# A change to a kernel

A Trainium2 kernel in Tile for eight cores. Each change is traced through the code before it is run; then its result is given, and at the end why.

## The inputs

From the reference program:

~~~python
kernel_name = 'mk_perceiver_d1_seqx_r8_101271'
~~~

The reference program's inputs, by name, type and shape, before any split over the cores:

~~~text
x: bfloat16 [2, 128, 256]
ctx_2048: bfloat16 [2, 2048, 256]
L0_xattn_Wq: bfloat16 [256, 256]
L0_xattn_Wk: bfloat16 [256, 256]
L0_xattn_Wv: bfloat16 [256, 256]
L0_attn_W_qkv: bfloat16 [256, 768]
L0_attn_b_qkv: bfloat16 [768]
L0_attn_W_out: bfloat16 [256, 256]
L0_attn_b_out: bfloat16 [256]
L0_ffn_gate_w: bfloat16 [64, 256]
L0_ffn_w_gate_up: bfloat16 [64, 352, 256]
L0_ffn_w_down: bfloat16 [64, 256, 176]
L0_ffn_ws_gate_up: bfloat16 [704, 256]
L0_ffn_ws_down: bfloat16 [256, 352]
~~~

## The kernel

This version passes the check below.

~~~python
import math
import concourse.bass as bass
from concourse import mybir
from concourse.bass import MemoryType
from concourse.masks import make_identity
from contextlib import ExitStack
BF = mybir.dt.bfloat16
F32 = mybir.dt.float32
ACT = mybir.ActivationFunctionType
ALU = mybir.AluOpType
AX = mybir.AxisListType
ET = mybir.EngineType
HG = ("core_b", "hbm")
ALL8 = ("core_a", "core_b", "hbm")
def input_shard_spec():
    return {
        "x": ("core_a", None, None),
        "ctx_2048": ("core_a", None, None),
        "L0_xattn_Wk": (HG, None),
        "L0_xattn_Wv": (HG, None),
        "L0_attn_W_qkv": (None, HG),
        "L0_attn_b_qkv": (HG,),
        "L0_ffn_w_gate_up": (ALL8, None, None),
        "L0_ffn_w_down": (ALL8, None, None),
        "L0_ffn_ws_down": (None, ALL8),
    }
def bc(ap, axis, n):
    ap = ap.unsqueeze(axis)
    shape = list(ap.shape)
    shape[axis] = n
    return ap.to_broadcast(shape)
def kernel(tc, ins, outs):
    with ExitStack() as es:
        _kernel(tc, ins, outs, es)
def _kernel(tc, ins, outs, es):
    nc = tc.nc
    full = lambda h: h[tuple(slice(None) for _ in h.shape)]
    ins = {n: full(h) for n, h in ins.items()}
    out = full(outs[0])
    x_d, ctx_d = ins["x"], ins["ctx_2048"]
    groups = [list(range(8))]
    cst = es.enter_context(tc.tile_pool(name="cst", bufs=1))
    wrk = es.enter_context(tc.tile_pool(name="wrk", bufs=2))
    region = tc.manual_schedule(engines={ET.PE, ET.Activation, ET.DVE, ET.SP, ET.Pool})
    region.__enter__()
    xs = cst.tile([128, 256], BF, name="xs")
    wkv = cst.tile([128, 2, 128], BF, name="wkv")
    wq = cst.tile([128, 2, 256], BF, name="wq")
    ctxT = cst.tile([128, 2, 2048], BF, name="ctxT")
    starts, chunks = [0, 2, 4, 8, 12], [2, 2, 4, 4, 4]
    def load_ctx(t, n):
        r = slice(t * 128, (t + n) * 128)
        nc.sync.dma_start_transpose(out=ctxT[:, :, r], in_=ctx_d[0, r, :])
    nc.scalar.dma_start(out=wq[:], in_=ins["L0_xattn_Wq"].rearrange("(o p) d -> p o d", p=128))
    nc.scalar.dma_start(out=wkv[:, 1, :], in_=ins["L0_xattn_Wv"].rearrange("r (h d) -> (r h) d", h=2))
    nc.scalar.preload_act_table_set("natural_log_exp_and_others")
    nc.sync.dma_start(out=xs[:], in_=x_d[0])
    nc.sync.dma_start(out=wkv[:, 0, :], in_=ins["L0_xattn_Wk"].rearrange("r (h d) -> (r h) d", h=2))
    load_ctx(0, 4)
    load_ctx(4, 4)
    load_ctx(8, 8)
    ps = es.enter_context(tc.tile_pool(name="ps", bufs=1, space=MemoryType.PSUM))
    cnt = [0, 0, 0]
    def bk(b, shape, dt=F32):
        cnt[0] += 1
        return ps.tile(shape, dt, name=f"b{b}_{cnt[0]}", offset=2048 * b, bufs=1)
    def ps_s():
        cnt[1] += 1
        return bk(2 * ((cnt[1] + 1) % 2), [128, 2, 512])
    def ps_tr(shape, dt=BF):
        cnt[2] += 1
        return bk(4 + cnt[2] % 2, shape, dt)
    def ps_pj(shape):
        return bk(6, shape)
    ones = cst.tile([128, 128], BF, name="ones")
    nc.vector.memset(ones[:], 1.0)
    eps5 = cst.tile([128, 1], F32, name="eps5")
    nc.vector.memset(eps5[:], 1e-5)
    eps6 = cst.tile([128, 1], F32, name="eps6")
    nc.vector.memset(eps6[:], 1e-6)
    qh = cst.tile([128, 544], BF, name="qh")
    nc.vector.memset(qh[:], 0.0)
    pid = nc.vector.partition_id()
    grp = pid % 4
    bat = pid // 4
    idf = cst.tile([128, 128], F32, name="idf")
    make_identity(nc, idf[:])
    idb = cst.tile([128, 128], BF, name="idb")
    nc.vector.tensor_copy(idb[:], idf[:])
    acc = bk(7, [128, 2, 128])
    def warm(n):
        for _ in range(n):
            nc.tensor.matmul(
                acc[:, 0, :], lhsT=ones[:], rhs=ones[:], start=True, stop=True, skip_group_check=True
            )
    warm(22)
    wgu_d = ins["L0_ffn_w_gate_up"]
    guT = cst.tile([128, 2, 2, 1408], BF, name="guT")
    wd = cst.tile([128, 2, 8, 176], BF, name="wd")
    wqkv = cst.tile([128, 2, 192], BF, name="wqkv")
    wout = cst.tile([64, 4, 256], BF, name="wout")
    bout = cst.tile([128, 256], BF, name="bout")
    bqkv = cst.tile([128, 192], BF, name="bqkv")
    gw = cst.tile([64, 256], BF, name="gw")
    sgu = cst.tile([44, 2, 256], BF, name="sgu")
    sd = cst.tile([128, 2, 44], BF, name="sd")
    nc.sync.dma_start(out=wqkv[:], in_=ins["L0_attn_W_qkv"].rearrange("(k p) n -> p k n", p=128))
    dr = es.enter_context(tc.tile_pool(name="dr", bufs=1, space=MemoryType.DRAM))
    gud = dr.tile([2, 8, 176, 256], BF, name="gud")
    for s in range(2):
        nc.sync.dma_start(out=gud[s], in_=wgu_d[:, s * 176 : (s + 1) * 176, :])
    nc.sync.dma_start(out=wout[:], in_=ins["L0_attn_W_out"].rearrange("(g p) n -> p g n", p=64))
    nc.sync.dma_start(out=bqkv[:], in_=ins["L0_attn_b_qkv"].partition_broadcast(128))
    nc.sync.dma_start(out=bout[:], in_=ins["L0_attn_b_out"].partition_broadcast(128))
    nc.sync.dma_start(out=gw[:], in_=ins["L0_ffn_gate_w"])
    for hh in range(2):
        nc.sync.dma_start(
            out=wd[:, hh], in_=ins["L0_ffn_w_down"][:, hh * 128 : (hh + 1) * 128, :].rearrange("e p f -> p e f")
        )
    wsg = ins["L0_ffn_ws_gate_up"].rearrange("(s f) d -> f s d", s=2)
    nc.sync.dma_start(out=sgu[:], in_=wsg[bass.ds(nc.sync.partition_id() * 44, 44), :, :])
    nc.sync.dma_start(out=sd[:], in_=ins["L0_ffn_ws_down"].rearrange("(k p) f -> p k f", p=128))
    for s in range(2):
        nc.sync.dma_start_transpose(out=guT[:, :, s], in_=gud[s].rearrange("e f d -> (e f) d"))
    guv = guT[:].rearrange("p k s (e j i) -> p k s i (e j)", e=8, j=16)
    vaug = cst.tile([128, 16, 8, 32], BF, name="vaug")
    for v in range(4):
        nc.gpsimd.memset(vaug[:, 4 * v : 4 * v + 4, :, 8:9], 1.0)
    qz = cst.tile([128, 4, 512], BF, name="qz")
    nc.gpsimd.memset(qz[:], 0.0)
    vs = cst.tile([128, 4, 17], BF, name="vs")
    mpad = cst.tile([128, 4, 32], BF, name="mpad")
    qk = cst.tile([128, 2, 4, 32], BF, name="qk")
    wc = cst.tile([128, 2, 192], BF, name="wc")
    st1 = wrk.tile([128, 6], F32, name="st1")
    mv1 = wrk.tile([128, 2], F32, name="mv1")
    nc.vector.bn_stats(st1[:], xs[:])
    nc.vector.bn_aggr(mv1[:], st1[:])
    xc = wrk.tile([128, 256], BF, name="xc")
    nc.vector.tensor_scalar(xc[:], xs[:], mv1[:, 0:1], None, op0=ALU.subtract)
    epsq = wrk.tile([128, 1], F32, name="epsq")
    def cp(eng, o, i):
        nc.vector.tensor_copy(o, i) if eng == "v" else nc.scalar.copy(o, i)
    kT = cst.tile([128, 8, 128], BF, name="kT")
    U = [dict() for _ in range(5)]
    def stepB(u, pk, t0=0, t1=9):
        for t in range(t0, min(t1, chunks[u])):
            c = (starts[u] + t) * 128
            for k in range(2):
                nc.tensor.matmul(
                    pk[:, t, :], lhsT=ctxT[:, k, c : c + 128], rhs=wkvT[:, k, :], start=(k == 0), stop=(k == 1)
                )
        U[u]["pk"] = pk
    def kview(t, n, s):
        return t.rearrange("p n (h d s) -> p (n h) d s", h=8, s=2)[:, :, :, s]
    def stepB2(u):
        n = chunks[u]
        kv = wrk.tile([128, 4, 128], BF, name="kv")
        nc.vector.tensor_copy(kv[:, 0:n], U[u]["pk"][:, 0:n])
        U[u]["kv"] = kv
    def stepC(u):
        s, n = starts[u], chunks[u]
        kv = U[u]["kv"][:, 0:n]
        ksq = wrk.tile([128, 32, 8], F32, name="ksq")
        nc.gpsimd.tensor_tensor(ksq[:, 0 : 8 * n], kview(kv, n, 0), kview(kv, n, 0), op=ALU.mult)
        nc.gpsimd.tensor_copy(vaug[:, s : s + n, :, 0:8].rearrange("p n h d -> p (n h) d"), kview(kv, n, 1))
        U[u]["ksq"] = ksq
    def stepD(u):
        n = chunks[u]
        ssk = wrk.tile([128, 32], F32, name="ssk", bufs=5)
        nc.vector.tensor_reduce(ssk[:, 0 : 8 * n], U[u]["ksq"][:, 0 : 8 * n], axis=AX.X, op=ALU.add)
        U[u]["ssk"] = ssk
    def stepE(u):
        m = 8 * chunks[u]
        lnk = wrk.tile([128, 32], F32, name="lnk")
        nc.scalar.activation(lnk[:, 0:m], U[u]["ssk"][:, 0:m], ACT.Ln, bias=eps6[:], scale=0.125)
        rk = wrk.tile([128, 32], F32, name="rk", bufs=5)
        nc.scalar.activation(rk[:, 0:m], lnk[:, 0:m], ACT.Exp, scale=-0.5)
        U[u]["rk"] = rk
    def stepF(u, src):
        m = 8 * chunks[u]
        kh = wrk.tile([128, 32, 8], BF, name="kh", bufs=5)
        nc.vector.tensor_tensor(kh[:, 0:m], src, bc(U[u]["rk"][:, 0:m], 2, 8), op=ALU.mult)
        U[u]["kh"] = kh
    def stepG(u):
        s, n = starts[u], chunks[u]
        pkt = bk(4 if u == 1 else 5, [128, n // 2, 128], BF)
        khf = U[u]["kh"][:].rearrange("p a d -> p (a d)")
        for t in range(n // 2):
            nc.tensor.transpose(pkt[:, t, :], khf[:, t * 128 : (t + 1) * 128], idb[:])
        nc.vector.tensor_copy(kT[:, s // 2 : (s + n) // 2, :], pkt[:])
    def lnk(u):
        m = 8 * chunks[u]
        U[u]["lnk"] = wrk.tile([128, 32], F32, name="lnk")
        nc.scalar.activation(U[u]["lnk"][:, 0:m], U[u]["ssk"][:, 0:m], ACT.Ln, bias=eps6[:], scale=0.125)
    def rk(u):
        m = 8 * chunks[u]
        U[u]["rk"] = wrk.tile([128, 32], F32, name="rk", bufs=5)
        nc.scalar.activation(U[u]["rk"][:, 0:m], U[u]["lnk"][:, 0:m], ACT.Exp, scale=-0.5)
    wqT = cst.tile([128, 2, 2, 32], BF, name="wqT")
    pwq = bk(0, [128, 4, 128], BF)
    for k in range(2):
        for o in range(2):
            nc.tensor.transpose(pwq[:, 2 * k + o, :], wq[:, o, k * 128 : (k + 1) * 128], idb[:])
    p = bk(4, [128, 2, 128], BF)
    for v in range(2):
        nc.tensor.transpose(p[:, v, :], wkv[:, v, :], idb[:])
    pxc = bk(1, [128, 2, 128], BF)
    for k in range(2):
        nc.tensor.transpose(pxc[:, k, :], xc[:, k * 128 : (k + 1) * 128], idb[:])
    warm(4)
    nc.vector.tensor_copy(wqT[:].rearrange("p k o c -> p (k o) c"), pwq[:, :, bass.ds(grp * 32, 32)])
    nc.vector.tensor_scalar(epsq[:], mv1[:, 1:2], 1e-5, 1e-6, op0=ALU.add, op1=ALU.mult)
    xcT = cst.tile([128, 2, 128], BF, name="xcT")
    nc.vector.tensor_copy(xcT[:], pxc[:])
    wkvT = cst.tile([128, 2, 128], BF, name="wkvT")
    nc.scalar.copy(wkvT[:].rearrange("p k (v r) -> p v r k", v=2), p[:].rearrange("p v (r k) -> p v r k", k=2))
    pq = bk(1, [128, 64])
    for k in range(2):
        nc.tensor.matmul(
            pq[:], lhsT=xcT[:, k, :], rhs=wqT[:, k].rearrange("p o c -> p (o c)"), start=(k == 0), stop=(k == 1)
        )
    sq = wrk.tile([128, 64], F32, name="sq")
    nc.scalar.activation(sq[:], pq[:], ACT.Square)
    ssq = wrk.tile([128, 8], F32, name="ssq")
    nc.vector.tensor_reduce(ssq[:], sq[:].rearrange("p (h d) -> p h d", d=8), axis=AX.X, op=ALU.add)
    lnq = wrk.tile([128, 8], F32, name="lnq")
    nc.scalar.activation(lnq[:], ssq[:], ACT.Ln, bias=epsq[:], scale=0.125)
    rq = wrk.tile([128, 8], F32, name="rq")
    pk0 = bk(2, [128, 2, 128])
    stepB(0, pk0)
    pk1 = bk(6, [128, 2, 128])
    stepB(1, pk1)
    def ksqa(u, pk):
        ksq_ = wrk.tile([128, 32, 8], F32, name="ksq")
        nc.scalar.activation(ksq_[:, 0:16], kview(pk[:], 2, 0), ACT.Square)
        U[u]["ksq"] = ksq_
    ksqa(0, pk0)
    nc.scalar.activation(rq[:], lnq[:], ACT.Exp, scale=-0.5)
    ksqa(1, pk1)
    stepD(0)
    pk2 = bk(5, [128, 4, 128])
    stepB(2, pk2)
    lnk(0)
    for c in range(2):
        nc.vector.tensor_tensor(
            qh[:].rearrange("p (h x) -> p h x", x=136)[:, :, 64 * c : 64 * c + 64].rearrange(
                "p h (o y) -> p o h y", o=2
            )[:, :, :, 0:8],
            pq[:].rearrange("p (o h d) -> p o h d", o=2, d=8),
            bc(rq[:].rearrange("p (o h) -> p o h", o=2), 3, 8), op=ALU.mult,
        )
    pqT = [bk(0, [128, 2, 128], BF), bk(3, [128, 2, 128], BF)]
    for c in range(4):
        nc.tensor.transpose(pqT[c // 2][:, c % 2, :], qh[:, 128 * c : 128 * c + 128], idb[:])
    stepD(1)
    rk(0)
    lnk(1)
    qbd = cst.tile([128, 4, 128], BF, name="qbd")
    qbdf = qbd[:].rearrange("p h q -> p (h q)")
    stepF(0, kview(pk0[:], 2, 0))
    nc.scalar.copy(qbd[:, 2:4], pqT[1][:])
    nc.vector.tensor_copy(qbd[:, 0:2], pqT[0][:])
    rk(1)
    pkt0 = bk(1, [128, 128], BF)
    nc.tensor.transpose(pkt0[:], U[0]["kh"][:].rearrange("p a d -> p (a d)")[:, 0:128], idb[:])
    nc.vector.tensor_copy(kT[:, 0, :], pkt0[:])
    nc.scalar.copy(vaug[:, 0:2, :, 0:8].rearrange("p n h d -> p (n h) d"), kview(pk0[:], 2, 1))
    nc.scalar.copy(vaug[:, 2:4, :, 0:8].rearrange("p n h d -> p (n h) d"), kview(pk1[:], 2, 1))
    warm(4)
    stepF(1, kview(pk1[:], 2, 0))
    sps, pts = {}, {}
    def S(t):
        sp = ps_s()
        for j in range(2):
            r = 64 * (t % 2) + 32 * j
            if t < 4:
                nc.tensor.matmul(
                    sp[:, j, :], lhsT=kT[r : r + 32, t // 2, :], rhs=qbdf[r : r + 32, :], start=True, stop=True,
                    tile_position=(r, 0),
                )
            else:
                nc.tensor.matmul(sp[:, j, :], lhsT=kT[:, t // 2, :], rhs=qz[:, r // 32, :], start=True, stop=True)
        sps[t] = sp
    def E(t):
        pt = wrk.tile([128, 2, 4, 128], BF, name="p", bufs=4)
        nc.scalar.activation(pt[:].rearrange("p j h q -> p j (h q)"), sps[t][:], ACT.Exp, scale=float(8 ** -0.5))
        pts[t] = pt
    pv = acc[:, 0, 0:72].rearrange("p (j h d) -> p j h d", j=2, h=4)
    def PV(t):
        for j in range(2):
            for h in range(4):
                nc.tensor.matmul(
                    pv[:, j, h, :], lhsT=pts[t][:, j, h, :], rhs=vaug[:, t, 4 * j + h, 0:9],
                    start=(t == 0 and j == 0 and h == 0), stop=(t == 15), skip_group_check=True,
                )
    wdf = wd[:].rearrange("p h e f -> p h (e f)")
    wdT = cst.tile([128, 12, 256], BF, name="wdT")
    sguT = cst.tile([128, 2, 2, 128], BF, name="sguT")
    gwT = cst.tile([128, 2, 64], BF, name="gwT")
    def trS(p):
        psg = p[:, 0:176].rearrange("p (s k f) -> p s k f", s=2, k=2)
        for s in range(2):
            for k in range(2):
                nc.tensor.transpose(psg[:, s, k, :], sgu[:, s, k * 128 : (k + 1) * 128], idb[0:44, 0:44])
        psd = p[0:44, 256:512].rearrange("p (k h) -> p k h", k=2)
        for k in range(2):
            nc.tensor.transpose(psd[:, k, :], sd[:, k, :], idb[:])
        pgw = p[:, 512:640].rearrange("p (k e) -> p k e", k=2)
        for k in range(2):
            nc.tensor.transpose(pgw[:, k, :], gw[:, k * 128 : (k + 1) * 128], idb[0:64, 0:64])
        nc.scalar.copy(sguT[:, :, :, 0:44], psg)
        nc.scalar.copy(wdT[0:44, 11, :].rearrange("p (k h) -> p k h", k=2), psd)
        nc.scalar.copy(gwT[:], pgw)
    x1 = cst.tile([128, 8, 64], BF, name="x1")
    def stepBh(u, h):
        if h == 0:
            U[u]["pk"] = bk({3: 4, 4: 6}[u], [128, 4, 128])
        stepB(u, U[u]["pk"], 2 * h, 2 * h + 2)
    def stepV(u, eng):
        s, n = starts[u], chunks[u]
        eng.tensor_copy(
            vaug[:, s : s + n, :, 0:8].rearrange("p n h d -> p (n h) d"), kview(U[u]["kv"][:, 0:n], n, 1)
        )
    def stepC2(u):
        n = chunks[u]
        ksq = wrk.tile([128, 32, 8], BF, name="ksqb")
        k_ = kview(U[u]["kv"][:, 0:n], n, 0)
        nc.vector.tensor_tensor(ksq[:, 0 : 8 * n], k_, k_, op=ALU.mult)
        U[u]["ksq"] = ksq
        stepV(u, nc.gpsimd)
    S(0)
    S(1)
    stepG(1)
    for v in range(4):
        nc.gpsimd.tensor_copy(qz[32 * v : 32 * v + 32, v, :], qbdf[32 * v : 32 * v + 32, :])
    region.__exit__(None, None, None)
    nc.gpsimd.memset(sguT[:], 0.0)
    nc.gpsimd.memset(wdT[:, 11, :], 0.0)
    es.enter_context(tc.manual_schedule(engines={ET.PE, ET.Activation, ET.DVE, ET.SP}))
    def ksqr(u):
        ksq = wrk.tile([128, 32, 8], BF, name="ksqb")
        U[u]["kk"] = kk = wrk.tile([128, 32, 8], BF, name="kk")
        nc.vector.tensor_copy(kk[:], kview(U[u]["pk"][:], 4, 0))
        nc.vector.tensor_tensor(ksq[:], kk[:], kk[:], op=ALU.mult)
        U[u]["ksq"] = ksq
        stepD(u)
    def vcopy(u):
        s = starts[u]
        nc.vector.tensor_copy(
            vaug[:, s : s + 4, :, 0:8].rearrange("p n h d -> p (n h) d"), kview(U[u]["pk"][:], 4, 1)
        )
    def sq2():
        ksqr(2)
    ksq4 = lambda: ksqr(4)
    v4 = lambda: vcopy(4)
    def slotF(u):
        stepF(u, kview(U[u]["kv"][:], 4, 0))
    def kvsq(u):
        stepB2(u)
        stepC2(u)
        stepD(u)
    def warm6(n):
        w6 = bk(6, [128, 128])
        for _ in range(n):
            nc.tensor.matmul(w6[:], lhsT=ones[:], rhs=ones[:], start=True, stop=True)
    I32 = mybir.dt.int32
    def newton(u, eng):
        m = 8 * chunks[u]
        a = wrk.tile([128, 32], F32, name="nwa")
        eng.tensor_scalar(a[:, 0:m], U[u]["ssk"][:, 0:m], 0.125, 1e-6, op0=ALU.mult, op1=ALU.add)
        y = wrk.tile([128, 32], F32, name="rk", bufs=5)
        eng.tensor_scalar(
            y[:, 0:m].bitcast(I32), a[:, 0:m].bitcast(I32), -0.5, float(0x5F3759DF), op0=ALU.mult, op1=ALU.add
        )
        yield
        t = wrk.tile([128, 32], F32, name="nwt")
        for _ in range(2):
            eng.tensor_tensor(t[:, 0:m], y[:, 0:m], y[:, 0:m], op=ALU.mult)
            yield
            if eng is nc.vector:
                eng.scalar_tensor_tensor(t[:, 0:m], t[:, 0:m], -0.5, a[:, 0:m], op0=ALU.mult, op1=ALU.mult)
                yield
                eng.scalar_tensor_tensor(y[:, 0:m], t[:, 0:m], 1.5, y[:, 0:m], op0=ALU.add, op1=ALU.mult)
            else:
                eng.tensor_tensor(t[:, 0:m], t[:, 0:m], a[:, 0:m], op=ALU.mult)
                eng.tensor_scalar(t[:, 0:m], t[:, 0:m], -0.5, 1.5, op0=ALU.mult, op1=ALU.add)
                eng.tensor_tensor(y[:, 0:m], t[:, 0:m], y[:, 0:m], op=ALU.mult)
            yield
        U[u]["rk"] = y
    def run(g):
        for _ in g:
            pass
    pre = {}
    mid = {
        0: lambda: (stepBh(3, 0), stepBh(3, 1)),
        1: lambda: (stepF(2, U[2]["kk"][:]), stepG(2)),
    }
    post = {
        0: lambda: (ksqr(2), run(newton(2, nc.vector)), vcopy(2)),
        1: lambda: (ksqr(3), run(newton(3, nc.vector)), vcopy(3)),
        2: lambda: (stepBh(4, 0), stepBh(4, 1)),
        3: lambda: (ksqr(4), run(newton(4, nc.gpsimd)), vcopy(4)),
        5: lambda: (stepF(3, U[3]["kk"][:]), stepG(3)),
        8: lambda: (stepF(4, U[4]["kk"][:]), stepG(4)),
        12: lambda: (center(), consts()),
    }
    def norm_check():
        z = wrk.tile([128, 136], F32, name="z")
        c = 0
        for s_, r_, m in [(U[u]["ssk"], U[u]["rk"], 8 * chunks[u]) for u in range(5)] + [(ssq, rq, 8)]:
            nc.gpsimd.tensor_tensor(z[:, c : c + m], s_[:, 0:m], r_[:, 0:m], op=ALU.mult)
            nc.gpsimd.tensor_tensor(z[:, c : c + m], z[:, c : c + m], r_[:, 0:m], op=ALU.mult)
            c += m
        nc.gpsimd.tensor_scalar(z[:], z[:], 16.0, None, op0=ALU.is_gt)
        nc.gpsimd.tensor_tensor(z[:, 0:8], z[:, 0:8], z[:, 128:136], op=ALU.add)
        for m in (64, 32, 16, 8, 4, 2, 1):
            nc.gpsimd.tensor_tensor(z[:, 0:m], z[:, 0:m], z[:, m : 2 * m], op=ALU.add)
        zm = wrk.tile([1, 1], F32, name="zm")
        nc.gpsimd.tensor_reduce(zm[:], z[:, 0:1], axis=AX.C, op=ALU.add)
        bad = wrk.tile([1, 1], mybir.dt.int32, name="bad")
        nc.gpsimd.tensor_scalar(bad[:], zm[:, 0:1], 0.0, None, op0=ALU.is_gt)
        return nc.values_load(bad[:], engines=[ET.Pool], min_val=0, max_val=1)
    xown = cst.tile([128, 2, 32], BF, name="xown")
    selx = cst.tile([128, 16], BF, name="selx")
    def center():
        pw = bk(6, [128, 192])
        for k in range(2):
            nc.tensor.matmul(pw[:], lhsT=ones[:], rhs=wp[:, k].rearrange("p s c -> p (s c)"), start=(k == 0), stop=(k == 1))
        nc.vector.scalar_tensor_tensor(
            wc[:], bc(pw[:], 1, 2), -1.0 / 256, wp[:].rearrange("p k s c -> p k (s c)"), op0=ALU.mult, op1=ALU.add
        )
    def consts():
        for s in range(3):
            nc.vector.tensor_copy(
                bq[:, s].rearrange("p (h d) -> p h d", h=4),
                bqkv[:].rearrange("p (h c) -> p h c", h=4)[:, :, 16 * s : 16 * s + 16],
            )
        nc.vector.tensor_copy(selx[:], idb[:, bass.ds(pid * 16, 16)])
        nc.vector.tensor_copy(xown[:], xs[:].rearrange("p (j c) -> p j c", j=2)[:, :, bass.ds(grp * 32, 32)])
        with nc.allow_low_precision(reason="0/1 mask"):
            nc.vector.tensor_reduce(selr[:], idf[:].rearrange("p (r a) -> p a r", r=8), axis=AX.X, op=ALU.add)
    wp = cst.tile([128, 2, 3, 64], BF, name="wp")
    bq = cst.tile([128, 3, 64], BF, name="bq")
    selr = cst.tile([128, 16], BF, name="selr")
    for t in range(16):
        E(t)
        if t in pre:
            pre[t]()
        if t + 2 < 16:
            S(t + 2)
        if t in mid:
            mid[t]()
        PV(t)
        if t in post:
            post[t]()
        if t == 10:
            cc1_ctx = tc.collective(replica_groups=groups, shared_outs=[x1[:]], sems=1)
            cc1 = cc1_ctx.__enter__()
            for s in range(3):
                for k in range(2):
                    nc.gpsimd.tensor_copy(
                        wp[:, k, s].rearrange("p (h d) -> p h d", h=4),
                        wqkv[:, k].rearrange("p (h c) -> p h c", h=4)[:, :, 16 * s : 16 * s + 16],
                    )
            unsafe = norm_check()
            nc.gpsimd.memset(vs[:], 1.0)
            nc.gpsimd.memset(mpad[:], 0.0)
            nc.gpsimd.memset(qk[:], 0.0)
    def max_attention():
        g = nc.gpsimd
        qd = dr.tile([64, 128], BF, name="qd")
        md = dr.tile([8, 16, 128], F32, name="md")
        me = dr.tile([8, 128], F32, name="me")
        nd = dr.tile([8, 9, 128], F32, name="nd")
        for o in range(2):
            for h in range(4):
                r = 32 * o + 8 * h
                g.dma_start(out=qd[r : r + 8, :], in_=qbd[r : r + 8, h, :])
        qB = cst.tile([128, 64, 128], BF, name="qB")
        g.dma_start(out=qB[:].rearrange("p c q -> p (c q)"), in_=qd[:].flatten().partition_broadcast(128))
        kall = cst.tile([128, 16, 8, 8], BF, name="kall")
        for u in range(5):
            s, n = starts[u], chunks[u]
            g.tensor_copy(kall[:, s : s + n], U[u]["kh"][:, 0 : 8 * n].rearrange("p (t h) d -> p t h d", h=8))
        base = cst.tile([128, 1], F32, name="base")
        g.memset(base[:], math.exp(8 ** -0.5))
        pr = cst.tile([128, 5, 16, 128], F32, name="pr")
        m1 = cst.tile([1, 128], F32, name="m1")
        mb = cst.tile([128, 128], F32, name="mb")
        n1 = cst.tile([1, 9, 128], F32, name="n1")
        sc, m16 = pr[:, 4], pr[0:16, 0]
        for h in range(8):
            for e in range(2):
                g.tensor_tensor(
                    pr[:, 0:4], bc(kall[:, :, h, 4 * e : 4 * e + 4].rearrange("p t d -> p d t"), 3, 128),
                    bc(qB[:, 8 * h + 4 * e : 8 * h + 4 * e + 4, :], 2, 16), op=ALU.mult,
                )
                g.tensor_tensor(pr[:, 0:2], pr[:, 0:2], pr[:, 2:4], op=ALU.add)
                if e:
                    g.tensor_tensor(sc, sc, pr[:, 0], op=ALU.add)
                    g.tensor_tensor(sc, sc, pr[:, 1], op=ALU.add)
                else:
                    g.tensor_tensor(sc, pr[:, 0], pr[:, 1], op=ALU.add)
            g.tensor_reduce(m16[0:1], sc, axis=AX.C, op=ALU.max)
            g.dma_start(out=md[h : h + 1], in_=m16[0:1])
            g.dma_start(out=m16[:, 0, :], in_=md[h])
            g.tensor_reduce(m1[:], m16[:, 0, :], axis=AX.C, op=ALU.max)
            g.dma_start(out=me[h : h + 1, :], in_=m1[:])
            g.dma_start(out=mb[:], in_=me[h, :].partition_broadcast(128))
            g.tensor_tensor(sc, sc, bc(mb[:], 1, 16), op=ALU.subtract)
            scf = sc.rearrange("p t q -> p (t q)")
            g.tensor_tensor(scf, base[:].to_broadcast([128, 2048]), scf, op=ALU.pow)
            for e in range(2):
                g.tensor_tensor(
                    pr[:, 0:4], bc(vaug[:, :, h, 4 * e : 4 * e + 4].rearrange("p t d -> p d t"), 3, 128),
                    bc(sc, 1, 4), op=ALU.mult,
                )
                w = 4 + e
                for n in (8, 4, 2, 1):
                    g.tensor_tensor(pr[:, 0:w, 0:n], pr[:, 0:w, 0:n], pr[:, 0:w, n : 2 * n], op=ALU.add)
                g.tensor_reduce(n1[:, 4 * e : 4 * e + w], pr[:, 0:w, 0], axis=AX.C, op=ALU.add)
            g.dma_start(out=nd[h : h + 1], in_=n1[:])
        num = cst.tile([128, 8, 9], F32, name="num")
        g.dma_start(out=num[:], in_=nd[:].rearrange("h d q -> q h d"))
        neg = cst.tile([128, 1], F32, name="neg")
        g.memset(neg[:], -1.0)
        g.tensor_tensor(num[:, :, 8], num[:, :, 8], neg[:].to_broadcast([128, 8]), op=ALU.pow)
        g.tensor_tensor(num[:, :, 0:8], num[:, :, 0:8], bc(num[:, :, 8], 2, 8), op=ALU.mult)
        g.tensor_tensor(
            mine[:].rearrange("p j (h d) -> p j h d", d=8), num[:, :, 0:8].rearrange("p (j h) d -> p j h d", j=2),
            xown[:].rearrange("p j (h d) -> p j h d", d=8), op=ALU.add,
        )
    def warmb(b, n):
        t = bk(b, [128, 128])
        for _ in range(n):
            nc.tensor.matmul(t[:], lhsT=ones[:], rhs=ones[:], start=True, stop=True)
    rden = wrk.tile([128, 2, 4], F32, name="rden")
    nc.vector.reciprocal(rden[:], pv[:, :, :, 8])
    o1 = wrk.tile([128, 2, 4, 8], F32, name="o1")
    nc.vector.tensor_tensor(
        o1[:].rearrange("p j h d -> p (j h) d"), pv[:, :, :, 0:8].rearrange("p j h d -> p (j h) d"),
        bc(rden[:].rearrange("p j h -> p (j h)"), 2, 8), op=ALU.mult,
    )
    mine = wrk.tile([128, 2, 32], BF, name="mine")
    nc.vector.tensor_tensor(
        mine[:], o1[:].rearrange("p j h d -> p j (h d)"),
        xown[:], op=ALU.add,
    )
    with tc.If(unsafe != 0):
        max_attention()
    (recv,) = cc1.sems
    inc = cc1.remote_dma_broadcast_einops(
        x1[:], mine[:].rearrange("p j c -> p (j c)"), remote_sem=recv, repeat="R p f -> S p R f"
    )
    cc1.wait_inc(recv, inc, acquire=[x1[:]])
    cc1_ctx.__exit__(None, None, None)
    banks = [4, 5, 6, 0, 1, 2, 3, 4, 5]
    def trans(blk, n, bank, eng):
        p = bk(bank, [128, n, 2, 128], BF)
        for a in range(n):
            for k in range(2):
                nc.tensor.transpose(p[:, a, k, :], blk(a, k), idb[:])
        return p
    def late_wd(i0, n, bank, eng):
        p = trans(lambda a, k: wdf[:, k, i0 + a :: 11], n, bank, eng)
        cp(eng, wdT[:, i0 : i0 + n, :].rearrange("p i (k h) -> p i k h", k=2), p[:])
    late_wd(0, 2, 4, "s")
    late_wd(2, 3, 5, "v")
    warmb(7, 10)
    warmb(7, 5)
    at = cst.tile([64, 8, 128], BF, name="at")
    cc2_ctx = tc.collective(replica_groups=groups, shared_outs=[at[:]], sems=1)
    cc2 = cc2_ctx.__enter__()
    def rstd_of(var, name):
        ln = wrk.tile([128, 1], F32, name="ln_" + name)
        nc.scalar.activation(ln[:], var, ACT.Ln, bias=eps5[:])
        r = wrk.tile([128, 1], F32, name="r_" + name)
        nc.scalar.activation(r[:], ln[:], ACT.Exp, scale=-0.5)
        return r
    x1o = x1[:, bass.ds(bat * 4, 4), :]
    x1c = wrk.tile([128, 256], BF, name="x1c")
    nc.vector.tensor_copy(
        x1c[:].rearrange("p (j g c) -> p g j c", j=2, g=4), x1o.rearrange("p g (j c) -> p g j c", j=2)
    )
    p = bk(6, [128, 2, 128], BF)
    for k in range(2):
        nc.tensor.transpose(p[:, k, :], x1c[:, k * 128 : (k + 1) * 128], idb[:])
    st2 = wrk.tile([128, 6], F32, name="st2")
    nc.vector.bn_stats(st2[:], x1c[:])
    mv2 = wrk.tile([128, 2], F32, name="mv2")
    x1T = wrk.tile([128, 2, 128], BF, name="x1T")
    nc.vector.tensor_copy(x1T[:], p[:])
    nc.vector.bn_aggr(mv2[:], st2[:])
    r2 = rstd_of(mv2[:, 1:2], "2")
    warmb(7, 5)
    pp = bk(4, [128, 192])
    for k in range(2):
        nc.tensor.matmul(pp[:], lhsT=x1T[:, k, :], rhs=wc[:, k, :], start=(k == 0), stop=(k == 1))
    nc.vector.scalar_tensor_tensor(
        qk[:].rearrange("p s h c -> p (s h) c")[:, :, 0:16], pp[:, 0:128].rearrange("p (h d) -> p h d", d=16), r2[:],
        bq[:, 0:2].rearrange("p s (h d) -> p (s h) d", d=16), op0=ALU.mult, op1=ALU.add,
    )
    warmb(7, 12)
    qkT = wrk.tile([128, 2, 128], BF, name="qkT")
    for s in range(2):
        pt_ = bk(5 + s, [128, 128], BF)
        nc.tensor.transpose(pt_[:], qk[:, s].rearrange("p h c -> p (h c)"), idb[:])
        cp("vs"[s], qkT[:, s, :], pt_[:])
    warmb(7, 7)
    qsT, ksT = qkT[:, 0, :], qkT[:, 1, :]
    nc.vector.scalar_tensor_tensor(
        vs[:, :, 0:16], pp[:, 128:192].rearrange("p (h d) -> p h d", d=16), r2[:],
        bq[:, 2].rearrange("p (h d) -> p h d", d=16), op0=ALU.mult, op1=ALU.add,
    )
    sq_, ss = [], []
    for hp in range(2):
        s = bk(2 * hp, [128, 2, 512])
        sq_.append(s)
        for u in range(2):
            r = 32 * (2 * hp + u)
            nc.tensor.matmul(s[:, u, 0:128], lhsT=qsT[r : r + 16, :], rhs=ksT[r : r + 16, :], start=True, stop=True, tile_position=(r, 0))
    for hp in range(2):
        nc.vector.tensor_reduce(mpad[:, 2 * hp : 2 * hp + 2, 0:1], sq_[hp][:, :, 0:128], axis=AX.X, op=ALU.max, negate=True)
    for hp in range(2):
        s = bk(4 + 2 * hp, [128, 2, 512])
        ss.append(s)
        for u in range(2):
            r = 32 * (2 * hp + u)
            nc.tensor.matmul(s[:, u, 0:128], lhsT=ksT[r : r + 16, :], rhs=qsT[r : r + 16, :], start=True, stop=False, tile_position=(r, 0))
    mTs = []
    for hp in range(2):
        pm = bk(hp, [64, 128], BF)
        nc.tensor.transpose(pm[:], mpad[:, 2 * hp : 2 * hp + 2].rearrange("p h c -> p (h c)"), idb[:])
        mT = wrk.tile([64, 128], BF, name=f"mT{hp}")
        cp("sv"[hp], mT[:], pm[:])
        mTs.append(mT)
    px = [bk(2, [128, 256]), bk(3, [128, 256])]
    def px_init(b):
        nc.tensor.matmul(
            px[b][:], lhsT=idb[:], rhs=x1[:, 4 * b : 4 * b + 4, :].rearrange("p g (j c) -> p j g c", j=2),
            start=True, stop=False,
        )
        nc.tensor.matmul(px[b][:], lhsT=idb[:], rhs=bout[:], start=False, stop=False)
    pt = wrk.tile([128, 4, 128], BF, name="pt")
    for hp in range(2):
        for u in range(2):
            nc.tensor.matmul(
                ss[hp][:, u, 0:128], lhsT=ones[32 * u : 32 * u + 1, :], rhs=mTs[hp][32 * u : 32 * u + 1, :],
                start=False, stop=True, tile_position=(32 * u, 0),
            )
        nc.scalar.activation(pt[:, 2 * hp : 2 * hp + 2, :], ss[hp][:, :, 0:128], ACT.Exp, scale=0.25)
    px_init(0)
    pa = bk(0, [128, 4, 17])
    for h in range(4):
        nc.tensor.matmul(pa[:, h, :], lhsT=pt[:, h, :], rhs=vs[:, h, :], start=True, stop=True)
    px_init(1)
    rs = wrk.tile([128, 4], F32, name="rs")
    nc.vector.reciprocal(rs[:], pa[:, :, 16])
    ao = wrk.tile([128, 4, 16], BF, name="ao")
    nc.vector.tensor_tensor(ao[:], pa[:, :, 0:16], bc(rs[:], 2, 16), op=ALU.mult)
    pao = bk(6, [64, 128], BF)
    nc.tensor.transpose(pao[:], ao[:].rearrange("p h d -> p (h d)"), idb[:])
    mine2 = wrk.tile([64, 128], BF, name="mine2")
    nc.vector.tensor_copy(mine2[:], pao[:])
    (recv,) = cc2.sems
    inc = cc2.remote_dma_broadcast_einops(at[:], mine2[:], remote_sem=recv, repeat="R p f -> S p R f")
    cc2.wait_inc(recv, inc, acquire=[at[:]])
    cc2_ctx.__exit__(None, None, None)
    late_wd(5, 3, 5, "s")
    late_wd(8, 3, 6, "v")
    trS(bk(7, [128, 1024], BF))
    rv = cst.tile([128, 512], BF, name="rv")
    cc3_ctx = tc.collective(replica_groups=groups, shared_outs=[rv[:]], sems=1)
    cc3 = cc3_ctx.__enter__()
    for b in range(2):
        for g in range(4):
            nc.tensor.matmul(px[b][:], lhsT=at[:, 4 * b + g, :], rhs=wout[:, g, :], start=False, stop=(g == 3))
    xT = cst.tile([128, 2, 256], BF, name="xT")
    mv3 = cst.tile([128, 2, 2], F32, name="mv3")
    xn3 = cst.tile([128, 2, 256], BF, name="xn3")
    r3 = []
    for b in range(2):
        st3 = wrk.tile([128, 6], F32, name="st3")
        nc.vector.bn_stats(st3[:], px[b][:])
        nc.vector.bn_aggr(mv3[:, b, :], st3[:])
        r3.append(rstd_of(mv3[:, b, 1:2], "3"))
    nc.scalar.preload_act_table_set("silu_and_others")
    for b in range(2):
        nc.vector.tensor_scalar(
            xn3[:, b, :], px[b][:], mv3[:, b, 0:1], r3[b][:], op0=ALU.subtract, op1=ALU.mult
        )
    x2 = cst.tile([128, 2, 256], F32, name="x2")
    for b in range(2):
        nc.scalar.copy(x2[:, b, :], px[b][:])
    pl = [bk(0, [128, 64]), bk(1, [128, 64])]
    warmb(1, 18)
    for b in range(2):
        pxt = bk(6 + b, [128, 2, 128], BF)
        for k in range(2):
            nc.tensor.transpose(pxt[:, k, :], xn3[:, b, k * 128 : (k + 1) * 128], idb[:])
        nc.vector.tensor_copy(xT[:, :, b * 128 : (b + 1) * 128], pxt[:])
        if b == 0:
            warmb(1, 3)
    def PL(b):
        for k in range(2):
            nc.tensor.matmul(
                pl[b][:], lhsT=xT[:, k, b * 128 : (b + 1) * 128], rhs=gwT[:, k, :], start=(k == 0), stop=(k == 1)
            )
    top = wrk.tile([128, 2, 8], F32, name="top")
    ntop = wrk.tile([128, 2], F32, name="ntop")
    th = wrk.tile([128, 2, 64], F32, name="th")
    ex = wrk.tile([128, 2, 64], F32, name="ex")
    s64 = wrk.tile([128, 2], F32, name="s64")
    s6 = wrk.tile([128, 2], F32, name="s6")
    w = wrk.tile([128, 2, 64], F32, name="w")
    hall = cst.tile([128, 12, 256], BF, name="hall")
    gus, sgs = {}, {}
    pairs = [[11, 0], [1, 2], [3, 4], [5, 6], [7, 8], [9, 10]]
    def GU(n, bs=slice(0, 256), gs=(0, 1)):
        if n not in gus:
            gus[n] = bk([4, 6, 2][n % 3], [128, 2, 2, 256])
        for g in gs:
            for a, i in enumerate(pairs[n]):
                for k in range(2):
                    lhsT = guv[:, k, g, i] if i < 11 else sguT[:, g, k, :]
                    nc.tensor.matmul(gus[n][:, g, a, bs], lhsT=lhsT, rhs=xT[:, k, bs], start=(k == 0), stop=(k == 1))
    def SI(n):
        sgs[n] = wrk.tile([128, 2, 256], BF, name="sg", bufs=3)
        nc.scalar.activation(sgs[n][:], gus[n][:, 0], ACT.Silu)
    us = {}
    def CU(n):
        us[n] = wrk.tile([128, 2, 256], BF, name="u", bufs=3)
        nc.scalar.copy(us[n][:], gus[n][:, 1])
    def HU(n):
        i = pairs[n][0]
        if n:
            nc.vector.tensor_tensor(hall[:, i : i + 2, :], sgs[n][:], us[n][:], op=ALU.mult)
        else:
            for a, i in enumerate(pairs[0]):
                nc.vector.tensor_tensor(hall[:, i, :], sgs[0][:, a], us[0][:, a], op=ALU.mult)
    def HC(n):
        i, q = (pairs[n][0], 2) if n else (0, 1)
        nc.vector.tensor_tensor(hall[:, i : i + q, :], hall[:, i : i + q, :], bc(comb[:], 1, q), op=ALU.mult)
    PL(0)
    GU(0, slice(0, 128), (0,))
    PL(1)
    GU(0, slice(0, 128), (1,))
    GU(0, slice(128, 256))
    for b in range(2):
        nc.vector.max(top[:, b, :], pl[b][:])
    nc.vector.tensor_scalar(ntop[:], top[:, :, 0], -0.5, None, op0=ALU.mult)
    for b in range(2):
        nc.scalar.activation(th[:, b, :], pl[b][:], ACT.Tanh, bias=ntop[:, b : b + 1], scale=0.5)
    ys_ = []
    def DN(n):
        for i, b in [(i, b) for i in pairs[n] for b in range(2)] if n < 5 else [(i, b) for b in range(2) for i in pairs[n]]:
                nc.tensor.matmul(
                    ys_[b][:], lhsT=hall[:, i, b * 128 : (b + 1) * 128], rhs=wdT[:, i, :],
                    start=(i == 11), stop=(i == 10),
                )
    nth = wrk.tile([128, 2, 64], F32, name="nth")
    nc.vector.tensor_scalar(nth[:], th[:], -1.0, 1.0, op0=ALU.mult, op1=ALU.add)
    nc.vector.reciprocal(nth[:], nth[:])
    for b in range(2):
        nc.vector.scalar_tensor_tensor(
            ex[:, b, :], th[:, b, :], 1.0, nth[:, b, :], op0=ALU.add, op1=ALU.mult, accum_out=s64[:, b : b + 1]
        )
    for b in range(2):
        nc.vector.scalar_tensor_tensor(
            w[:, b, :], pl[b][:], top[:, b, 5:6], ex[:, b, :], op0=ALU.is_ge, op1=ALU.mult, accum_out=s6[:, b : b + 1]
        )
    den = wrk.tile([128, 2], F32, name="den")
    nc.vector.scalar_tensor_tensor(den[:], s64[:], 1e-20, s6[:], op0=ALU.mult, op1=ALU.add)
    rd = wrk.tile([128, 2], F32, name="rd")
    nc.vector.reciprocal(rd[:], den[:])
    cmb = wrk.tile([128, 2, 8, 16], BF, name="cmb")
    for b in range(2):
        nc.vector.tensor_scalar(
            cmb[:, b], bc(w[:, b, bass.ds(pid * 8, 8)], 2, 16), rd[:, b : b + 1], None, op0=ALU.mult
        )
    comb = cst.tile([128, 256], BF, name="comb")
    for n in range(4):
        if n:
            GU(n)
        SI(n)
        CU(n)
    pc = bk(1, [128, 2, 128], BF)
    for b in range(2):
        nc.tensor.transpose(pc[:, b, :], cmb[:, b].rearrange("p e j -> p (e j)"), idb[:])
    HU(0)
    nc.vector.tensor_copy(comb[:], pc[:].rearrange("p b t -> p (b t)"))
    HC(0)
    for n in range(4, 6):
        GU(n)
        SI(n)
        CU(n)
    for n in range(1, 6):
        HU(n)
        HC(n)
    ys_ += [bk(0, [128, 256]), bk(1, [128, 256])]
    for n in range(6):
        DN(n)
    ys = wrk.tile([128, 2, 256], BF, name="ys")
    nc.vector.tensor_copy(ys[:, 0], ys_[0][:])
    nc.scalar.copy(ys[:, 1], ys_[1][:])
    (recv,) = cc3.sems
    inc = cc3.remote_dma_broadcast_einops(
        rv[:], ys[:].rearrange("p b h -> p (b h)"), remote_sem=recv, rearrange="R (S a) c -> S (R a) c", sizes={"a": 16}
    )
    x2s = cst.tile([128, 2, 2, 256], BF, name="x2s")
    nc.gpsimd.tensor_copy(x2s[:, 0], x2[:])
    nc.gpsimd.tensor_tensor(x2s[:, 1], x2[:], x2s[:, 0], op=ALU.subtract)
    cc3.wait_inc(recv, inc, acquire=[rv[:]])
    cc3_ctx.__exit__(None, None, None)
    fin = cst.tile([128, 512], BF, name="fin")
    cc4_ctx = tc.collective(replica_groups=groups, shared_outs=[fin[:]], sems=1)
    cc4 = cc4_ctx.__enter__()
    pr = [bk(4, [16, 256]), bk(5, [16, 256])]
    for b in range(2):
        for v in range(2):
            nc.tensor.matmul(pr[b][:], lhsT=selx[:], rhs=x2s[:, v, b, :], start=(v == 0), stop=False)
    warmb(2, 8)
    rsum = wrk.tile([16, 512], BF, name="rsum")
    for b in range(2):
        nc.tensor.matmul(pr[b][:], lhsT=selr[:], rhs=rv[:, 256 * b : 256 * b + 256], start=False, stop=True)
        cp("vs"[b], rsum[:, 256 * b : 256 * b + 256], pr[b][:])
    (recv,) = cc4.sems
    inc = cc4.remote_dma_broadcast_einops(fin[:], rsum[:], remote_sem=recv, repeat="R a c -> S (R a) c")
    cc4.wait_inc(recv, inc, acquire=[fin[:]])
    cc4_ctx.__exit__(None, None, None)
    nc.sync.dma_start(out=out.rearrange("b p h -> p b h"), in_=fin[:].rearrange("p (b h) -> p b h", b=2))
~~~

## The check

Each version is built for the chip and then run in the instruction-level simulator with its race detector on. The run must end, and the outputs must be finite and agree with the reference within bounds. A version can fail by a data race, a semaphore race, a deadlock, NaN or inf, wrong values, a read of memory that it has not written, or a refusal by the build. The simulator fills memory that was never written with NaN and refuses most reads of bytes that still belong to an earlier tile. Tile gives a tile its slot at its first write; tiles of one tag take their slots in the order in which the code first writes them, while other ready work may be reordered; a deadlock over slots is found when the kernel is built. The race detector takes semaphore waits and drains, with what follows from them, as order. Queue order serves between TensorE's matmuls and transposes, except in the row-tile case below; on another engine it does not order a compute instruction's write after an earlier compute instruction's read, whatever the distance. It also counts as data races, when nothing orders them, two engines on one PSUM bank and 32-partition quadrant, reads included; two matmuls from different row tiles of one tiling mode into one bank and quadrant; and two Pool instructions in which different Q7 cores both read or both write the same 16 partitions, the cores being counted from each operand's start partition. A wait on an engine's compute instruction covers its earlier compute instructions. Most reads of SBUF or PSUM bytes last written under another tensor's name are refused, padding included.

## Change 1, to the kernel above

~~~diff
--- before.py
+++ after.py
@@ -106,9 +106,8 @@
     sd = cst.tile([128, 2, 44], BF, name="sd")
     nc.sync.dma_start(out=wqkv[:], in_=ins["L0_attn_W_qkv"].rearrange("(k p) n -> p k n", p=128))
     dr = es.enter_context(tc.tile_pool(name="dr", bufs=1, space=MemoryType.DRAM))
-    gud = dr.tile([2, 8, 176, 256], BF, name="gud")
-    for s in range(2):
-        nc.sync.dma_start(out=gud[s], in_=wgu_d[:, s * 176 : (s + 1) * 176, :])
+    gun = cst.tile([128, 2, 2816], BF, name="gun")
+    nc.sync.dma_start_transpose(out=gun[:], in_=wgu_d.rearrange("e f d -> (e f) d"))
     nc.sync.dma_start(out=wout[:], in_=ins["L0_attn_W_out"].rearrange("(g p) n -> p g n", p=64))
     nc.sync.dma_start(out=bqkv[:], in_=ins["L0_attn_b_qkv"].partition_broadcast(128))
     nc.sync.dma_start(out=bout[:], in_=ins["L0_attn_b_out"].partition_broadcast(128))
@@ -120,8 +119,6 @@
     wsg = ins["L0_ffn_ws_gate_up"].rearrange("(s f) d -> f s d", s=2)
     nc.sync.dma_start(out=sgu[:], in_=wsg[bass.ds(nc.sync.partition_id() * 44, 44), :, :])
     nc.sync.dma_start(out=sd[:], in_=ins["L0_ffn_ws_down"].rearrange("(k p) f -> p k f", p=128))
-    for s in range(2):
-        nc.sync.dma_start_transpose(out=guT[:, :, s], in_=gud[s].rearrange("e f d -> (e f) d"))
     guv = guT[:].rearrange("p k s (e j i) -> p k s i (e j)", e=8, j=16)
     vaug = cst.tile([128, 16, 8, 32], BF, name="vaug")
     for v in range(4):
@@ -202,12 +199,12 @@
     for k in range(2):
         for o in range(2):
             nc.tensor.transpose(pwq[:, 2 * k + o, :], wq[:, o, k * 128 : (k + 1) * 128], idb[:])
+    pxc = bk(1, [128, 2, 128], BF)
+    for k in range(2):
+        nc.tensor.transpose(pxc[:, k, :], xc[:, k * 128 : (k + 1) * 128], idb[:])
     p = bk(4, [128, 2, 128], BF)
     for v in range(2):
         nc.tensor.transpose(p[:, v, :], wkv[:, v, :], idb[:])
-    pxc = bk(1, [128, 2, 128], BF)
-    for k in range(2):
-        nc.tensor.transpose(pxc[:, k, :], xc[:, k * 128 : (k + 1) * 128], idb[:])
     warm(4)
     nc.vector.tensor_copy(wqT[:].rearrange("p k o c -> p (k o) c"), pwq[:, :, bass.ds(grp * 32, 32)])
     nc.vector.tensor_scalar(epsq[:], mv1[:, 1:2], 1e-5, 1e-6, op0=ALU.add, op1=ALU.mult)
@@ -265,16 +262,24 @@
     pkt0 = bk(1, [128, 128], BF)
     nc.tensor.transpose(pkt0[:], U[0]["kh"][:].rearrange("p a d -> p (a d)")[:, 0:128], idb[:])
     nc.vector.tensor_copy(kT[:, 0, :], pkt0[:])
+    def kcopy(u):
+        U[u]["kk"] = kk = wrk.tile([128, 32, 8], BF, name="kk")
+        nc.vector.tensor_copy(kk[:], kview(U[u]["pk"][:], 4, 0))
+    def ksqr(u):
+        U[u]["ksq"] = ksq = wrk.tile([128, 32, 8], BF, name="ksqb")
+        nc.vector.tensor_tensor(ksq[:], U[u]["kk"][:], U[u]["kk"][:], op=ALU.mult)
+    kcopy(2)
     nc.scalar.copy(vaug[:, 0:2, :, 0:8].rearrange("p n h d -> p (n h) d"), kview(pk0[:], 2, 1))
     nc.scalar.copy(vaug[:, 2:4, :, 0:8].rearrange("p n h d -> p (n h) d"), kview(pk1[:], 2, 1))
     warm(4)
     stepF(1, kview(pk1[:], 2, 0))
+    ksqr(2)
     sps, pts = {}, {}
     def S(t):
         sp = ps_s()
         for j in range(2):
             r = 64 * (t % 2) + 32 * j
-            if t < 4:
+            if t < 2:
                 nc.tensor.matmul(
                     sp[:, j, :], lhsT=kT[r : r + 32, t // 2, :], rhs=qbdf[r : r + 32, :], start=True, stop=True,
                     tile_position=(r, 0),
@@ -332,38 +337,18 @@
     S(0)
     S(1)
     stepG(1)
+    stepD(2)
     for v in range(4):
         nc.gpsimd.tensor_copy(qz[32 * v : 32 * v + 32, v, :], qbdf[32 * v : 32 * v + 32, :])
     region.__exit__(None, None, None)
     nc.gpsimd.memset(sguT[:], 0.0)
     nc.gpsimd.memset(wdT[:, 11, :], 0.0)
     es.enter_context(tc.manual_schedule(engines={ET.PE, ET.Activation, ET.DVE, ET.SP}))
-    def ksqr(u):
-        ksq = wrk.tile([128, 32, 8], BF, name="ksqb")
-        U[u]["kk"] = kk = wrk.tile([128, 32, 8], BF, name="kk")
-        nc.vector.tensor_copy(kk[:], kview(U[u]["pk"][:], 4, 0))
-        nc.vector.tensor_tensor(ksq[:], kk[:], kk[:], op=ALU.mult)
-        U[u]["ksq"] = ksq
-        stepD(u)
     def vcopy(u):
         s = starts[u]
         nc.vector.tensor_copy(
             vaug[:, s : s + 4, :, 0:8].rearrange("p n h d -> p (n h) d"), kview(U[u]["pk"][:], 4, 1)
         )
-    def sq2():
-        ksqr(2)
-    ksq4 = lambda: ksqr(4)
-    v4 = lambda: vcopy(4)
-    def slotF(u):
-        stepF(u, kview(U[u]["kv"][:], 4, 0))
-    def kvsq(u):
-        stepB2(u)
-        stepC2(u)
-        stepD(u)
-    def warm6(n):
-        w6 = bk(6, [128, 128])
-        for _ in range(n):
-            nc.tensor.matmul(w6[:], lhsT=ones[:], rhs=ones[:], start=True, stop=True)
     I32 = mybir.dt.int32
     def newton(u, eng):
         m = 8 * chunks[u]
@@ -391,19 +376,35 @@
     def run(g):
         for _ in g:
             pass
-    pre = {}
+    def newton_v(u, v=None):
+        for n, _ in enumerate(newton(u, nc.vector)):
+            if n == 2 and v is not None:
+                vcopy(v)
+    def compact(k, s):
+        nc.vector.tensor_copy(
+            guT[:, k, s].rearrange("p (e f) -> p e f", e=8),
+            gun[:, k].rearrange("p (e s f) -> p s e f", e=8, s=2)[:, s],
+        )
+    pre = {
+        6: lambda: (stepF(3, U[3]["kk"][:]), stepG(3)),
+        10: lambda: stepG(4),
+    }
     mid = {
         0: lambda: (stepBh(3, 0), stepBh(3, 1)),
-        1: lambda: (stepF(2, U[2]["kk"][:]), stepG(2)),
+        1: lambda: (stepF(2, U[2]["kk"][:]), kcopy(3), stepG(2)),
     }
     post = {
-        0: lambda: (ksqr(2), run(newton(2, nc.vector)), vcopy(2)),
-        1: lambda: (ksqr(3), run(newton(3, nc.vector)), vcopy(3)),
-        2: lambda: (stepBh(4, 0), stepBh(4, 1)),
-        3: lambda: (ksqr(4), run(newton(4, nc.gpsimd)), vcopy(4)),
-        5: lambda: (stepF(3, U[3]["kk"][:]), stepG(3)),
-        8: lambda: (stepF(4, U[4]["kk"][:]), stepG(4)),
+        0: lambda: newton_v(2),
+        1: lambda: (ksqr(3), stepD(3), newton_v(3, 2)),
+        3: lambda: (stepBh(4, 0), stepBh(4, 1)),
+        6: lambda: (kcopy(4), ksqr(4), stepD(4), vcopy(3)),
+        7: lambda: newton_v(4),
+        9: lambda: (stepF(4, U[4]["kk"][:]), compact(0, 0)),
+        10: lambda: vcopy(4),
+        11: lambda: compact(0, 1),
         12: lambda: (center(), consts()),
+        13: lambda: compact(1, 0),
+        14: lambda: compact(1, 1),
     }
     def norm_check():
         z = wrk.tile([128, 136], F32, name="z")
~~~

### Trace

1. The hunks in order.
 - Hunk 1: DRAM tile `gud` and its two loads go; `gun` [128, 2, 2816] BF enters `cst`, filled by one transposing DMA on SP.
 - Hunk 2: the two transposing DMAs into `guT` go.
 - Hunk 3: the transposes into `pxc` (bank 1) now precede those into `p` (bank 4).
 - Hunk 4: `kcopy` and `ksqr` are split and called for u=2 ahead of the loop; `S` uses the row-tiled form only for t<2.
 - Hunk 5: `stepD(2)` follows `stepG(1)`; old helpers go.
 - Hunk 6: `newton_v` and `compact` enter; the `pre`, `mid` and `post` tables are rearranged, moving the three `vcopy` calls and the `stepG` calls for u=3 and 4. `stepG(2)` stays in `mid[1]`. Tags `kk`, `ksqb`, `nwa`, `nwt`, `rk`; banks 4, 5, 6.

2. Are the bytes of `gun` right? `wgu_d` holds 8 experts of 352 rows of 256, so `(e f) d` is [2816, 256], and the output is 128 by 2 by 2816. Row e*352 + s*176 + f maps under `"p (e s f) -> p s e f"` to the half s that the old slice `s * 176 : (s + 1) * 176` took. `compact` writes `guT[:, k, s]` as 8 by 176 = 1408 columns. The four calls (0,0), (0,1), (1,0), (1,1) at t=9, 11, 13, 14 cover all of `guT` before `GU` reads `guv`. The transpose is 2-byte, to SBUF, on SP, as the Trainium skill's DMA page demands, and the other transposes are on SP too, so there is one transposing stream. This place closes.

3. Does space run out? `gun` is 2*2816*2 = 11264 bytes per partition. The `cst` tiles come to about 145 KB with those of `max_attention`, and `wrk` to roughly 35 KB. With `gun` the total is near 191 KB, well short of the roughly 208 KiB usable. This is not a near limit.

4. Does the swap in hunk 3 break a bank? `pwq` is bank 0, `pxc` bank 1, `p` bank 4; the reader `nc.scalar.copy(wkvT...` still names `p` for the bank 4 tile, and `pq` in bank 1 comes after the copy of `pxc` into `xcT`. The swap only exchanges independent TensorE work.

5. Do S(2) and S(3) read prepared operands? S(2) is issued at t=0 and S(3) at t=1, with `kT[:, 1, :]` from `stepG(1)` and `qz[:, r // 32, :]`, r = 0, 32 and 64, 96. `qz` is zeroed by GpSimd and its four diagonal blocks are copied from `qbdf` before the region exits. The zeros keep the other heads' rows from contributing. The full 128-row form writes banks 0/1 and 2/3 through `ps_s` as before.

6. Are the tags `kk` and `ksqb` safe? Each has two slots. `kk` u=2 is last read by `stepF(2, ...)` in `mid[1]`; u=3 takes the second slot in that same entry; u=4 takes the first at `post[6]`, after u=2's last read. `ksqb` is read at once by `stepD`. `rk` has five slots, and `norm_check` at t=10 reads u=4's after `newton_v(4)` at t=7. No slot wait closes on itself here.

7. Bank 5 next. `pk2 = bk(5, [128, 4, 128])` is filled by `stepB(2, pk2)` and stored as `U[2]["pk"]`. Its readers are now `kcopy(2)` before the loop, and `vcopy(2)`. Where is `vcopy(2)`? `post[0]` is `newton_v(2)`, with v None, so the test `v is not None` fails and nothing is copied. `post[1]` has `newton_v(3, 2)`, which calls `vcopy(2)` at n==2. So the last read of `pk2` stands in `post[1]`.

8. Which tile next wants bank 5? `stepG` has `pkt = bk(4 if u == 1 else 5, [128, n // 2, 128], BF)`, so u=2 takes offset 2048*5. `mid[1]` is `(stepF(2, U[2]["kk"][:]), kcopy(3), stepG(2))`. In a loop trip the order is E, `pre`, S, `mid`, PV, `post`, so at t=1 `stepG(2)` precedes `vcopy(2)`. In the passing code `vcopy(2)` sat in `post[0]`, one trip ahead of `stepG(2)`, and bank 5 was free by then.

9. Can anything loosen this? The names differ, yet both are given the same explicit offset, so the two tiles are the same bytes; a [128, 4, 128] fp32 tile fills the whole 2 KiB bank. The transposes into `pkt` need `pk2` released, which needs `vcopy(2)`. `stepG(2)` ends with `nc.vector.tensor_copy(kT[:, s // 2 : (s + n) // 2, :], pkt[:])` on VectorE, which waits for those transposes. `vcopy(2)` is also on VectorE, later in the code, and `tc.manual_schedule(engines={ET.PE, ET.Activation, ET.DVE, ET.SP})` keeps that engine in code order. The chain is PE transpose, then VectorE copy to `kT`, then `vcopy(2)`, then release of `pk2`, then PE transpose: a cycle on every schedule.

10. Do the other moved copies meet the same fate? u=3 sits in bank 4: `kcopy(3)` in `mid[1]` and `vcopy(3)` in `post[6]`, with no other bank 4 tile in between; `stepG(3)` in `pre[6]` uses bank 5. u=4 sits in bank 6: read at `post[6]` and `post[10]`, and `center()` takes bank 6 at `post[12]`. `pk1` in bank 6 is read before the loop, ahead of `stepBh(4, 0)` at `post[3]`. `stepG(4)` in `pre[10]` follows `stepG(3)` in bank 5, whose copy is already made. PV(8) follows `vcopy(3)` and PV(12) follows `vcopy(4)`. Only u=2 is caught.

11. Weighing: the new load, the compaction and the tag reuse hold. The bank 5 cycle of steps 7 to 9 is certain, and a slot deadlock is found when the kernel is built, ahead of any simulated read. Were the transposes somehow let through, `vcopy(2)` would read bytes that belong to `pkt`, a lesser possibility. The forecast is a deadlock over bank 5 between `pk2` and the `pkt` of `stepG(2)`.

Verdict before the run: it deadlocks (chance of passing: 4 in 100).

### Result

The version deadlocked.

~~~text
concourse.bass_interp.DeadlockException: Deadlock detected!
Tile b5_18_367 (needed by I-368, InstMatmult from kernel.py::187) is waiting for a slot of tag 'offset=10240 bytes=2048 bufs=1 align_bytes=32' of pool 'ps' (bufs=1); all of that tag's slots are held by b5_8_249.
If the tiles on a line above must be live at the same time, raise bufs= for their tag or give some of them another tag.
If tiles on the same bytes must be live at the same time, give one of them other bytes, for example with offset= or a larger ring window.
Core 0, ins I-369, InstMatmult from kernel.py::187 deadlocked waiting for instruction I-368, InstMatmult from kernel.py::187 to start in instruction I-369
Core 0, ins I-370, InstTensorCopy from kernel.py::188 deadlocked waiting for instruction I-368, InstMatmult from kernel.py::187 to complete in instruction I-370
Core 0, ins I-370, InstTensorCopy from kernel.py::188 deadlocked waiting for instruction I-369, InstMatmult from kernel.py::187 to complete in instruction I-370
Core 0, ins I-371, InstMatmult from kernel.py::298 deadlocked waiting for instruction I-369, InstMatmult from kernel.py::187 to start in instruction I-371
Core 0, ins I-372, InstMatmult from kernel.py::298 deadlocked waiting for instruction I-371, InstMatmult from kernel.py::298 to start in instruction I-372
Core 0, ins I-373, InstMatmult from kernel.py::298 deadlocked waiting for instruction I-371, InstMatmult from kernel.py::298 to start in instruction I-373
Core 0, ins I-374, InstMatmult from kernel.py::298 deadlocked waiting for instruction I-373, InstMatmult from concourse/kernel
~~~

## Trying a fix

Steps 7 to 9 found this fault: the message's `b5_18_367`, at offset 10240 = 2048*5, is the `pkt` of `stepG(2)`, and the holder `b5_8_249` is `pk2`. A repair must put `vcopy(2)` before `stepG(2)`; `newton_v(2, 2)` in `post[0]` does so and keeps the interleaving.

~~~diff
--- before.py
+++ after.py
@@ -395,6 +395,6 @@
     }
     post = {
-        0: lambda: newton_v(2),
-        1: lambda: (ksqr(3), stepD(3), newton_v(3, 2)),
+        0: lambda: newton_v(2, 2),
+        1: lambda: (ksqr(3), stepD(3), newton_v(3)),
         3: lambda: (stepBh(4, 0), stepBh(4, 1)),
         6: lambda: (kcopy(4), ksqr(4), stepD(4), vcopy(3)),
~~~

The Newton generator yields more than three times, so the copy at n==2 is issued once in `post[0]`. Both readers of `pk2` then precede `stepG(2)` on VectorE, and bank 5 can be released. `vaug` for tiles 4 to 7 is filled before PV(4). No tile or space is added. The remaining risk is a fault that the deadlock hid, in the wide transpose into `gun` or in `compact`; the layouts, slots and later banks agree, so a pass is expected. Chance of passing: 88 in 100.

The patched version passed the check.

The run confirms that bank 5 is released in time and that the wide transpose into `gun`, `compact` and the other moved calls pass together; none was tested alone, and the patched version was not run on a chip. The patch cures the fault. It moves `vcopy(2)` from between the instructions of `newton(3, nc.vector)` to between those of `newton(2, nc.vector)`. The "must" in the text before the run is too strong. By the code, a bank that is free at that point for the `pkt` of `stepG(2)`, such as bank 6, would break the cycle too. Calling `vcopy(2)` in `mid[1]` before `stepG(2)` is another place to mend, not run.

## Why change 1 failed

A slot is held until the last use of its tile is done. That rule is Tile's; the message shows only who holds the slot, and that `vcopy(2)` is the missing release comes from the code. Before the change, `vcopy(2)` in `post[0]` stood one trip ahead of `stepG(2)`, so the code order of VectorE let the release come first.

On a chip. The build stops while the instructions are being ordered, so no program exists and nothing reaches a chip.

The trace in hindsight. The forecast was right, by the right cause: steps 7 to 9 decided it. Step 3 is low: "`wrk` to roughly 35 KB" recounts to about 44,000 bytes, and "near 191 KB" to about 200,500 with `gun`, still under the limit. Step 6 says `ksqb` "is read at once by `stepD`"; for u=2, `S(0)`, `S(1)` and `stepG(1)` come between, harmlessly. Step 10's clearance of u=3 and u=4 and step 2's of the `gun` layout stand in the patched version, which passed. Step 11's lesser possibility, a read of `pkt`'s bytes, was not run and falls away with the repair.

To carry over. When a read of a PSUM tile is moved later in a loop table, check each later tile placed on the same bytes. Its first write waits for the moved read, so nothing that the moved read waits for, through data or through an engine kept in code order, may itself wait for that write. Here the `kT` copy was such an instruction. Placing the read ahead of that write in the code, or giving the later tile other bytes, avoids the cycle.
